# A change to a kernel

A Trainium2 kernel in raw Bass. Each change is traced through the code before it is run; then its result is given, and at the end why.

## The inputs

From the reference program:

~~~python
kernel_name = 'mk_flamingo_gated_d4_seqx_r8_2bd6b6'
~~~

The reference program's inputs, by name, type and shape:

~~~text
x: float32 [4, 512, 128]
ctx_1024: float32 [4, 77, 128]
mask_1x1xSxS2_ik0: int32 [1, 1, 512, 77]
g_xattn: float32 [4]
g_ffn: float32 [4]
L0_xattn_Wq: float32 [1024, 128]
L0_xattn_Wk: float32 [1024, 128]
L0_xattn_Wv: float32 [1024, 128]
L0_xattn_Wu: float32 [128, 1024]
L0_xattn_bu: float32 [128]
L0_xattn_qn_w: float32 [64]
L0_xattn_qn_b: float32 [64]
L0_xattn_kn_w: float32 [64]
L0_xattn_kn_b: float32 [64]
L0_ffn_W1: float32 [128, 512]
L0_ffn_b1: float32 [512]
L0_ffn_W2: float32 [512, 128]
L0_ffn_b2: float32 [128]
L1_xattn_gamma_media: float32 [128]
L1_xattn_beta_media: float32 [128]
L1_xattn_gamma_lat: float32 [128]
L1_xattn_beta_lat: float32 [128]
L1_xattn_Wq: float32 [128, 1024]
L1_xattn_bq: float32 [1024]
L1_xattn_Wkv: float32 [128, 2048]
L1_xattn_bkv: float32 [2048]
L1_xattn_Wo: float32 [1024, 128]
L1_xattn_bo: float32 [128]
L1_ffn_gate_w: float32 [128, 8]
L1_ffn_fc_w: float32 [8, 128, 512]
L1_ffn_proj_w: float32 [8, 512, 128]
L2_xattn_Wq: float32 [128, 128]
L2_xattn_Wkv: float32 [256, 128]
L2_xattn_Wo: float32 [128, 128]
L2_ffn_cn_w1: float32 [128, 128]
L2_ffn_cn_b1: float32 [128]
L2_ffn_cn_w2: float32 [128, 64]
L2_ffn_cn_b2: float32 [64]
L2_ffn_cn_w3: float32 [64, 32]
L2_ffn_cn_b3: float32 [32]
L2_ffn_cn_w4: float32 [32, 1]
L2_ffn_cn_b4: float32 [1]
L2_ffn_gc_w1: float32 [128, 64]
L2_ffn_gc_b1: float32 [64]
L2_ffn_gc_w2: float32 [64, 32]
L2_ffn_gc_b2: float32 [32]
L2_ffn_gc_w3: float32 [32, 1]
L2_ffn_gc_b3: float32 [1]
L2_ffn_adaptive_range: float32 [1]
L3_xattn_wq_w: float32 [128, 128]
L3_xattn_wq_b: float32 [128]
L3_xattn_wk_w: float32 [128, 128]
L3_xattn_wk_b: float32 [128]
L3_xattn_wv_w: float32 [128, 128]
L3_xattn_wv_b: float32 [128]
L3_xattn_wo_w: float32 [128, 128]
L3_xattn_wo_b: float32 [128]
L3_ffn_Wr: float32 [128, 8]
L3_ffn_br: float32 [8]
L3_ffn_W1: float32 [8, 128, 512]
L3_ffn_b1: float32 [8, 512]
L3_ffn_W2: float32 [8, 512, 128]
L3_ffn_b2: float32 [8, 128]
~~~

## The kernel

This version passes the check below. Parts that the changes do not touch are left out, as marked.

~~~python
from contextlib import ExitStack
import numpy as np
import concourse.bass as bass
from concourse import mybir
B, L, D = 4, 512, 128
PAIRS, NS = 2, 2
NT = L // 128
KEYS = 77
CHUNKS = 5
ROWS8 = 8 * KEYS
H0, DH0 = 16, 64
H1 = 8
# ... lines 13 to 76 left out
def schedule():
    big, turn, gen = Rotor(S0, S1), Rotor(T0, T1), Rotor(G0, G1)
    wide = Rotor(S0, S1, T0, T1)
    st = []
    def do(kind, *args):
        st.append((kind, args))
    def norm_stats(l, s):
        do("norm_stats", l, s)
    def norm_apply(l, s):
        if l == 2:
            do("norm_again", l, s)
        do("norm_apply", l, s)
        if l in BIASED:
            do("add_bias", l, s)
    def norm(l, s):
        norm_stats(l, s)
        norm_apply(l, s)
    def norm_turn(l, s):
        do("norm_turn", l, s, gen())
# ... lines 96 to 100 left out
    def choosing(l, s):
        return {0: (lambda: norm_stats(l, s),), 1: (lambda: norm_apply(l, s),), 2: (lambda: norm_turn(l, s),),
                3: (lambda: do("split_tokens", l, s), lambda: do("logits", l, s, gen()), lambda: gates(l, s, 0)),
                4: (lambda: gates(l, s, 1),), 5: (lambda: gates(l, s, 2),)}
    def small_attention(l, between={}):
        units = [(s, hf, t) for s in range(NS) for t in range(NT) for hf in range(2)]
        n, late, slots = len(units), 5, {}
        lag = 3 if l == 0 else 2
        for k in range(n + late):
            for step in between.get(k, ()) if k < n else ():
                step()
            if k < n:
                slot = big()
                do("scores", l, *units[k], slot)
                do("less_max", l, *units[k], slot, k)
                slots[k] = slot
            if 1 <= k < n + 1:
                do("exp", l, *units[k - 1], slots[k - 1], k - 1)
            if l == 0 and 1 <= k < n + 1:
                do("normalise", l, *units[k - 1], k - 1)
            if k == 8 + late - (l == 0):
                norm_stats(l + 1, 0)
            if k == 9 + late - (l == 0):
                norm_apply(l + 1, 0)
            if k >= 5 and k % 2 and l:
                s, _, t = units[k - 4]
                do("turn_heads", l, s, t, gen())
            if l and k >= late and (k - late) % 2:
                s, _, t = units[k - late]
                do("project_tile", l, s, t, gen())
            if lag < k < n + lag + 1 and l:
                do("mix_values", l, *units[k - lag - 1], k - lag - 1, gen())
            if lag < k < n + lag + 1 and not l and (k - lag - 1) % 2:
                s, _, t = units[k - lag - 1]
                do("mix_tile", s, t, k - lag - 1, gen())
            for step in between.get(k, ()) if k >= n else ():
                step()
            if lag <= k < n + lag:
                for r in range(2):
                    do("turn_probs", l, *units[k - lag], k - lag, r, turn())
# ... lines 141 to 146 left out
    for n in range(len(tiles) + 2):
        if n < len(tiles):
            slot = big()
            do("queries0", *tiles[n], slot)
        if n == 0:
            norm_turn(0, 0)
        if n == 3:
            norm_stats(0, 1)
        if n == 4:
            norm_apply(0, 1)
        if n == 5:
            norm_turn(0, 1)
# ... lines 159 to 162 left out
        if n >= 2:
            for h in range(2):
                do("turn_queries", *tiles[n - 2], n - 2, h, turn())
        if n < len(tiles):
            do("head_root", *tiles[n])
        if 6 <= n < 10:
            do("values0", (n - 6) // 2, n % 2, gen(), gen())
        before = slot
    for s in range(NS):
        do("media_norm", s)
    small_attention(0, {2: (lambda: do("media_turn", 0, gen()), lambda: do("media_turn", 1, gen())),
                        16: (lambda: norm_turn(1, 0),), 17: (lambda: hidden(1, 0, 0, 0),), 18: (lambda: hidden(1, 0, 0, 1),),
                        19: (lambda: hidden(1, 0, 0, 2),), 20: (lambda: hidden(1, 0, 0, 3),)})
    norm(1, 1)
    do("ffn_out", 0, gen())
    norm(2, 0)
    norm_turn(1, 1)
    hidden(1, 1, 0)
    do("ffn_out", 1, gen())
# ... lines 182 to 185 left out
    def rows_step(m):
# ... lines 187 to 191 left out
        if m >= 2:
            do("row_out", s, m - 2, TILES3 * s + m - 2, gen())
# ... lines 194 to 197 left out
    norm_turn(2, 0)
    for step in values1(0):
        do(*step, gen())
    do("shifts1", 0, gen())
    do("queries1", 0, 0, gen())
    for k in range(n + 5):
        if k < n:
            do("scores1", *units[k], big())
            do("softmax1", *units[k], k, st[-1][1][-1])
        if k == 3:
            norm_stats(2, 1)
        if k == 4:
            norm_apply(2, 1)
        if k == half // 4 + 1:
            do("norm_turn", 2, 1, spare(k))
# ... lines 213 to 216 left out
        if k == half + 9:
            norm_stats(3, 0)
        if k == half + 10:
            norm_apply(3, 0)
# ... lines 221 to 224 left out
        if 2 <= k < n + 2:
            for r in range(2):
                do("turn_probs1", *units[k - 2], k - 2, r, turn())
        if k == half + 12:
            do("norm_turn", 3, 0, spare(k))
# ... lines 230 to 236 left out
        if k == n + 4:
            do("heads_out", 1, G0)
            norm_stats(3, 1)
            norm_apply(3, 1)
        if n + 2 <= k < n + 4:
            rows_step(k - n - 2)
    def moe(l, s, between={}):
        for e in range(E + 1):
            if s == 0 and e == 0:
                do("split_tokens", l, 0)
            if e + 1 < E and in_parts(l, s, e + 1):
                do("split_weights", l, s, e + 1)
            if s == 0 and e == E - 1:
                do("split_weights", l, 1, 0)
            if e < E and (s or e > 1):
                hidden(l, s, e)
            for step in between.get(e, ()):
                step()
            if e in (2, 3) and l == 7:
                do(("turn_gates", "gate_bias")[e - 2], s, gen())
            if e:
                do("expert_out", l, s, e - 1, gen())
    between = {5: (lambda: norm_turn(3, 1),), 6: (lambda: do("logits", 3, 1, gen()), lambda: gates(3, 1, 0)),
               7: (lambda: gates(3, 1, 1), lambda: gates(3, 1, 2)),
               9: (lambda: do("places", 1, gen()), lambda: do("rows_out", 1)),
               13: (lambda: do("sum_columns", 0), lambda: do("sum_columns", 1)),
               16: (lambda: do("project_context", 4, 0, gen(), big()),),
               17: (lambda: do("project_context", 4, 1, gen(), big()), lambda: do("load_rows", 1),
                    lambda: do("rows_back", 0)),
               28: (lambda: do("combine", 0), lambda: norm_stats(4, 0)), 29: (lambda: norm_apply(4, 0),),
               31: (lambda: norm_turn(4, 0),), 33: (lambda: do("project_queries", 4, 0, turn(), turn()),)}
    for m in range(2, NS * (TILES3 + 2)):
        for step in between.get(m, ()):
            step()
        rows_step(m)
    twists = {}
    def cycle(s, n):
        c, stage = n // 5, n % 5
        if stage == 4:
            twists[s] = gen()
            do("cycle", s, c, 4, 0, twists[s])
        for half in range(2):
            if stage < 4:
                do("cycle", s, c, stage, half, wide())
            else:
                do("couple", s, c, half, twists[s])
    small_attention(4, {0: (lambda: do("rows_back", 1),), 6: (lambda: do("combine", 1), lambda: norm_stats(4, 1)),
                        7: (lambda: norm_apply(4, 1),), 8: (lambda: norm_turn(4, 1), lambda: do("project_queries", 4, 1, turn(), turn())),
                        15: (lambda: norm_turn(5, 0),), 17: (lambda: cycle(0, 0), lambda: do("global_net", 0, 0, gen())),
                        18: (lambda: cycle(0, 1), lambda: do("global_net", 0, 1, gen())),
                        19: (lambda: cycle(0, 2), lambda: do("global_net", 0, 2, gen())),
                        20: (lambda: do("global_net", 0, 3, None), lambda: cycle(0, 3))})
    late = 7
    for n in range(4, 15 + late):
        if n < 15:
            cycle(0, n)
        if n == 4:
            norm_stats(5, 1)
        if n == 5:
# ... lines 296 to 301 stand in the diff
            cycle(1, n - late)
        if n == 16:
            norm_stats(6, 0)
        if n == 17:
            norm_apply(6, 0)
        if 0 <= n - late < 4:
            do("global_net", 1, n - late, gen() if n - late < 3 else None)
# ... lines 309 to 319 stand in the diff
                        19: (lambda: gates(7, 0, 2), lambda: hidden(7, 0, 1, 1, 2)),
                        20: (lambda: hidden(7, 0, 1, 3),)})
    moe(7, 0, choosing(7, 1))
    moe(7, 1)
    return st
def program(nc, dram, known):
    steps = schedule()
    it = [0]
    signals = {}
    with ExitStack() as ctx:
        def sb(name, shape, dt=F32):
            return ctx.enter_context(nc.sbuf_tensor(name, shape, dt))
        def signal(name, order=None, credit=0):
            signals[name] = Signal(ctx.enter_context(nc.semaphore(name)), known, it, name, order, credit)
            return signals[name]
        W = {}
        group_of = {}
        group_tiles = {}
        for gname, parts in W_GROUPS:
            cols, total = columns(parts)
            group_tiles[gname] = sb("w_" + gname, [128, total])
            for name, (a, n) in cols.items():
                W[name] = group_tiles[gname][:, a:a + n]
                group_of[name] = gname
        vcols, nv = columns(VECS)
        vec = sb("vec", [128, nv])
        rcols, nr = columns(ROWS)
        rows = sb("rows", [E, nr])
        def V(name, i=0, p=128):
            a = vcols[name][0] + i
            return vec[0:p, a:a + 1]
        def R(name, p=1):
            a, n = rcols[name]
            return rows[0:p, a:a + n]
        ident = W["ident"]
        half_power = sb("half_power", [128, 16])
        eps = sb("eps", [128, 1])
        mask = sb("mask", [128, NT * KEYS], I32)
        barred = sb("barred", [128, NT, 4 * KEYS], mybir.dt.float32r)
        ident_r = sb("ident_r", [128, 128], mybir.dt.float32r)
        moe = sb("moe", [128, 8192])
        centre = sb("centre", [128, 16])
        scaled = sb("scaled", [128, 16])
        gates_t = sb("gates_t", [128, 8])
        x = sb("x", [128, NS, NT, 128])
        ctx_pad = sb("ctx_pad", [128, NS, 2 * PAD + KEYS])
        mix0 = sb("mix0", [128, H0, 128])
# ... lines 367 to 388 left out
        kh = sb("kh", [128, 2, L])
# ... lines 390 to 404 left out
        rot, cur = [qh, kh], kh
# ... lines 406 to 413 left out
        kbd = [arenaD[:, 1280 * s:1280 * s + 16 * KEYS].rearrange("p (h k) -> p h k", h=16) for s in range(NS)]
# ... lines 415 to 463 left out
        dve_step = signal("dve_step")
# ... lines 465 to 484 left out
        less_ready = signal("less_ready")
        gate_exp = signal("gate_exp")
        chosen_ready = signal("chosen_ready")
        placed = signal("placed")
        held_pool = signal("held_pool")
        cleared = signal("cleared")
        scattered = [signal(f"scattered_{s}") for s in range(NS)]
        rows_in = [[signal(f"rows_in_{s}_{h}") for h in range(2)] for s in range(NS)]
        weights_in = [signal(f"weights_in_{b}") for b in range(NB3)]
        rows_sent = [[signal(f"rows_sent_{s}_{g}") for g in range(3)] for s in range(NS)]
        rows_known = signal("rows_known")
        gathered = [signal(f"gathered_{s}") for s in range(NS)]
        high_part = signal("high_part")
        low_part = signal("low_part")
        gate_ready = signal("gate_ready")
        rotated = signal("rotated")
        heads_ready = signal("heads_ready")
        mean_ready = signal("mean_ready")
        coup_ready = signal("coup_ready")
        def unknown(signal, event):
            assert "total" not in known["filled_0"], event
            return signal.at(*event)
        def weights_there(n):
            loads = len(range(n % NB3, len(ROWS3), NB3))
            return weights_in[n % NB3].sem, it[0] * 16 * loads + 16 * (n // NB3 + 1)
        def group_sent(s, g):
            return rows_sent[s][g].sem, it[0] * 16 + 16
        def tensor_did(*event):
            for i in range(6):
                if (it[0],) + event in known[f"filled_{i}"]:
                    return filled[i].at(*event)
            return unknown(filled[0], event)
        def reader_did(*event):
            for i in range(6):
                if (it[0],) + event in known[f"filled_{i}"]:
                    return free[i].at(*event)
            return unknown(free[0], event)
        def need(eng, *names):
            for g in sorted({group_of[n] for n in names}):
                eng.wait_ge(loaded[g].sem, 16)
        def ctxT(s, a=0, n=KEYS):
            return ctx_pad[:, s, PAD + a:PAD + a + n]
        def by_pool(l, k):
            return l == 0 and k % 2 == 1
        def by_head(l, k):
            return False
        def parts_free(eng, l, s, e):
            n = PARTED.index((l, s, e))
            if n >= 2 and PARTED[n - 2][0] == l:
                eng.wait_ge(*tensor_did("hid", *PARTED[n - 2], FT - 1))
        def load_rows(eng, s):
            eng.wait_ge(scattered[s].sem, it[0] * 128 + 128)
            for h, (a, b) in enumerate(((0, 3), (3, TILES3))):
                eng.dma_start(xg[s][:, 128 * a:128 * b].rearrange("p (j d) -> p j d", d=128),
                              dram[f"rows{s}"][128 * a:128 * b, :].rearrange("(j p) d -> p j d", p=128)).then_inc(rows_in[s][h].sem, 16)
        NSMALL = 3
        block = ctx.enter_context(nc.Block())
        @block.sync
        def _(sp):
            def load_x(s, at):
                sp.dma_start(x[:, s, :, :].rearrange("p t d -> p (t d)"), dram["x"][:, bass.ds(at * (NS * L) + s * L, L)])\
                    .then_inc(loaded_x[s].sem, 16)
            def load_context(at):
                sp.dma_start(ctx_pad[:, :, PAD:PAD + KEYS],
                             dram["ctxT"][:, bass.ds(at * (NS * KEYS), NS * KEYS)].rearrange("p (s k) -> p s k", s=NS))\
                    .then_inc(loaded_ctx.sem, 16)
                sp.dma_start(ctx_rows[:].rearrange("p s d -> p (s d)"),
                             dram["ctx"][:, bass.ds(at * (NS * 128), NS * 128)]).then_inc(loaded_ctx.sem, 16)
            def pair_moves(pair, last):
                it[0] = pair
                sp.wait_ge(*tensor_did("proj", 0, 1, NT - 1))
                for n, (s, j) in enumerate(ROWS3):
                    if j == 0:
                        sp.wait_ge(*placed.at(s))
                    if n >= NB3:
                        sp.wait_ge(*tensor_did("ro", n - NB3))
                    expert = sp.value_load(expert_at[0:1, s, j:j + 1], min_val=0, max_val=E - 1)
                    sp.dma_start(moe_rows[n % NB3], dram["w_moe1"][:, bass.ds(expert * 1024, 1024)]).then_inc(weights_in[n % NB3].sem, 16)
                    if n == NB3 - 1:
                        load_rows(sp, 0)
                sp.wait_ge(*tensor_did("ro", len(ROWS3) - 1))
                sp.dma_start(moe[:], dram["w_moe3"]).then_inc(loaded_moe.sem, 16)
                if not last:
                    sp.wait_ge(*tensor_did("val", 6, 1))
                    load_context(pair + 1)
                for s in range(NS):
                    sp.wait_ge(*reader_did("out", 7, s, E - 1))
                    sp.dma_start(dram["out"][:, bass.ds(pair * (NS * L) + s * L, L)],
                                 x[:, s, :, :].rearrange("p t d -> p (t d)")).then_inc(stored[s].sem, 16)
                    if not last:
                        sp.wait_ge(stored[s].sem, pair * 16 + 16)
                        load_x(s, pair + 1)
            load_x(0, 0)
            load_context(0)
            sp.dma_start(vec[:], dram["vec"]).then_inc(loaded_small.sem, 16)
            sp.dma_start(rows[:], dram["rows"]).then_inc(loaded_small.sem, 16)
            sp.dma_start(mask[:], dram["mask"]).then_inc(loaded_small.sem, 16)
            for i in range(3):
                sp.dma_start(moe[:, 2048 * i:2048 * i + 2048], dram[f"w_folds{i}"]).then_inc(loaded_folds[i].sem, 16)
            load_x(1, 0)
# ... lines 585 to 593 left out
        def _(pe):
# ... lines 595 to 634 left out
            def norm_turn(l, s, i):
                pe.wait_ge(*xn_ready.at(l, s))
                take(i)
                for t in range(NT):
                    last = tr(slot(i, 128, at=128 * t), xn[:, s, t, :], 128)
                last.then_inc(*filled[i].mark("norm", l, s))
# ... lines 641 to 673 left out
            def scores(l, s, hf, t, i):
# ... lines 675 to 685 left out
                else:
                    for r in range(2):
                        h = 4 * (2 * hf + r)
                        last = mm(slot(i, 4 * KEYS, at=512 * r), rot[s][:, 0, t * 128:(t + 1) * 128],
                                  kbd[s][:, h:h + 4, :].rearrange("p j k -> p (j k)"), stop=l == 4, shared=l == 6)
# ... lines 691 to 828 left out
            def places(s, i):
# ... lines 830 to 834 left out
                for t in range(NT):
                    c = chosen[:, E * t:E * t + E]
                    if t < NT - 1:
                        mm(slot(i, E * (NT - 1 - t), at=E * (t + 1)).rearrange("p (r e) -> p r e", e=E), W["ones"],
                           c.unsqueeze(1).broadcast_to([128, NT - 1 - t, E]), start=False, stop=t == NT - 2, shared=True)
# ... lines 840 to 842 left out
            def row_turn(s, j, n, i):
                pe.wait_ge(rows_in[s][int(j >= 3)].sem, it[0] * 16 + 16)
                take(i)
                tr(slot(i, 128), xg[s][:, 128 * j:128 * j + 128], 128).then_inc(*filled[i].mark("rt", n))
            def row_hidden(s, j, n, i):
                pe.wait_ge(*weights_there(n))
                read(i, "rt", n)
# ... lines 850 to 872 left out
            def project_context(l, s, i, n):
# ... lines 874 to 885 left out
            def project_queries(l, s, j, k):
# ... lines 887 to 903 left out
            def cycle(s, c, stage, half, i):
                src, q = (xnT if c == 0 else cur)[:, s, :], slice(256 * half, 256 * half + 256)
                if stage == 0 and c:
                    pe.wait_ge(*coup_ready.at(s, c - 1, half))
                if stage == 0 and not c:
                    read(i, "norm", 5, s)
                if stage in (1, 2, 3):
                    read(i, "cy", s, c, stage - 1, half)
                take(i)
                if stage == 0:
                    last = mm(slot(i, 256), W["cw1"], src[:, q])
                elif stage == 4:
                    last = mm(slot(i, L), W["twist"], src)
                else:
                    last = mm(slot(i, 256), W[("cw2", "cw3", "cw4")[stage - 1]], net[:, 4 * s + stage - 1, q])
                last.then_inc(*filled[i].mark("cy", s, c, stage, half))
            def cycle_out(s, i):
# ... lines 921 to 925 left out
            parts = dict(norm_turn=norm_turn, values0=values0, queries0=queries0, turn_queries=turn_queries,
# ... lines 927 to 930 left out
                         turn_gates=turn_gates, gate_bias=gate_bias, project_context=project_context, project_queries=project_queries, global_net=global_net,
                         places=places, row_turn=row_turn, row_hidden=row_hidden, row_out=row_out,
                         cycle=cycle, cycle_out=cycle_out)
# ... lines 934 to 944 left out
        def _(act):
            def f(out, in_, func, **kw):
                return nc.scalar.activation(out, in_, func, **kw)
            def norm_turn(l, s, i):
                act.wait_ge(*filled[i].at("norm", l, s))
                if l == 2:
                    last = f(xnT[:, s, :], slot(i, L), ACT.Identity, scale=V("gl"), bias=V("bl"))
                else:
                    last = f(xnT[:, s, :], slot(i, L), ACT.Copy)
                last.then_inc(*free[i].mark("norm", l, s))
            def repeat_context(s):
# ... lines 956 to 958 left out
                f(ctx_again[:, s, 0:ROWS8].rearrange("p (h k) -> p h k", h=8), c.unsqueeze(1).broadcast_to([128, 8, KEYS]),
# ... lines 960 to 1032 left out
            def row_turn(s, j, n, i):
                act.wait_ge(*filled[i].at("rt", n))
                f(xgT[n % 2], slot(i, 128), ACT.Copy).then_inc(*free[i].mark("rt", n))
# ... lines 1036 to 1094 left out
            def cycle(s, c, stage, half, i):
                if stage == 4:
                    return
                q = slice(256 * half, 256 * half + 256)
                act.wait_ge(*filled[i].at("cy", s, c, stage, half))
                if stage == 3 and c:
                    act.wait_ge(*coup_ready.at(s, c - 1, half))
                if stage < 3:
                    last = f(net[:, 4 * s + stage, q], slot(i, 256), ACT.Gelu, bias=V(("cb1", "cb2", "cb3")[stage]))
                else:
                    last = f(net[:, 4 * s + 3, q], slot(i, 256), ACT.Tanh, scale=0.5, bias=scaled[:, 10:11])
                last.then_inc(*free[i].mark("cy", s, c, stage, half))
            parts = dict(norm_turn=norm_turn, repeat_context=repeat_context, head_norm=head_norm, head_root=head_root,
# ... lines 1108 to 1110 left out
                         send_rows=send_rows, load_rows=take_rows,
                         values1=values1, queries1=queries1, softmax1=softmax1,
                         turn_probs1=turn_probs1, gates=gates, global_net=global_net, cycle=cycle)
            def load(*groups):
                for g in groups:
                    act.dma_start(group_tiles[g][:], dram["w_" + g]).then_inc(loaded[g].sem, 16)
            load("first", "second")
            act.wait_ge(loaded_small.sem, 16 * NSMALL)
            load("rest0", "l2", "l3")
            a = vcols["g"][0]
            f(gates_t[:, :], vec[:, a:a + 8], ACT.Tanh).then_inc(gates_tanh.sem, 1)
            act.wait_ge(consts_ready.sem, 6)
            for g in range(2):
                act.wait_ge(folded.sem, g + 1)
                for r in range(2):
                    f(mix0[:, 8 * g:8 * g + 8, :].rearrange("p (m r) e -> p m r e", r=2)[:, :, r, :],
                      psum[:, 512 * (2 * g + r):512 * (2 * g + r) + 512].rearrange("p (m e) -> p m e", m=4), ACT.Copy)\
                        .then_inc(fold_kept.sem, 1)
            act.wait_ge(folded.sem, 3)
            for n in range(2):
                f(mix1[:, 4 * n:4 * n + 4, :].rearrange("p m e -> p (m e)"), psum[:, 2048 + 512 * n:2560 + 512 * n], ACT.Copy)\
                    .then_inc(fold_kept.sem, 1)
            act.wait_ge(folded.sem, 5)
            f(cross1[:, 0:4, :].rearrange("p h c -> p (h c)"), slot(G1), ACT.Copy, scale=-float(128 ** -0.5)).then_inc(fold_kept.sem, 1)
            act.wait_ge(folded.sem, 6)
            f(cross1[:, 4:8, :].rearrange("p h c -> p (h c)"), psum[:, 0:512], ACT.Copy, scale=-float(128 ** -0.5)).then_inc(fold_kept.sem, 1)
            act.wait_ge(fold_kept.sem, 8)
            for i in (S0, S1, T0, T1, G1):
                act.sem_inc(free[i].sem, 1)
            for pair in range(PAIRS):
                it[0] = pair
                for kind, args in steps:
                    if kind in parts:
                        parts[kind](*args)
            it[0] = 0
        @block.gpsimd
        def _(pool):
            def norm_stats(l, s, again=False):
                pool.wait_ge(*var_ready.at(l, s, again))
                nc.gpsimd.tensor_tensor(rs[:, s, int(again), :], ve[:, s, int(again), :], half_power[:, 0:NT], ALU.pow)\
                    .then_inc(*rstd_ready.mark(l, s, again))
            def norm_again(l, s):
                norm_stats(l, s, True)
            def clear_keys0(s):
                if s == 1:
                    pool.wait_ge(folded.sem, 6)
                nc.gpsimd.memset(kbd0_flat[s], 0.0).then_inc(*kbd0_clear.mark(s))
            def project_context(l, s, i, n):
                need(pool, "block")
                pool.wait_ge(*reader_did("kv", l, s))
                nc.gpsimd.tensor_tensor(kbd[s], rot[s][:, 1, 0:KEYS].unsqueeze(1).broadcast_to([128, 16, KEYS]),
                                        W["block"].unsqueeze(2).broadcast_to([128, 16, KEYS]), ALU.mult)\
                    .then_inc(*heads_ready.mark(l, s))
            def sum_columns(s):
                for g in range(2):
                    last = nc.gpsimd.tensor_copy(vsum[s][:, :, g, 64:72], own_head)
                last.then_inc(*sums_set.mark(s))
            def add_bias(l, s):
                pool.wait_ge(*xn_ready.at(l, s))
                nc.gpsimd.tensor_tensor(x[:, s, :, :], x[:, s, :, :],
                                        gbias[:, BIASED.index(l), :].unsqueeze(1).broadcast_to([128, NT, 128]), ALU.add)\
                    .then_inc(*bias_added.mark(l, s))
            def rows_out(s):
                pool.wait_ge(*rows_known.at(s))
                pool.wait_ge(cleared.sem, 16 * NS)
                pool.sem_inc(held_pool.sem, 1)
                for n in range(2 * NT):
                    nc.gpsimd.indirect_dma_start(dram[f"rows{s}"], bass.IndirectOffsetOnAxis(ap=row_at[:, s, n:n + 1], axis=0),
                                                 xn[:, s, n % NT, :], None).then_inc(scattered[s].sem, 16)
            def rows_back(s):
                for g in range(3):
                    pool.wait_ge(*group_sent(s, g))
                pool.sem_inc(held_pool.sem, 1)
                for n in range(2 * NT):
                    nc.gpsimd.indirect_dma_start(back[s][:, 128 * n:128 * n + 128], None, dram[f"outs{s}"],
                                                 bass.IndirectOffsetOnAxis(ap=row_at[:, s, n:n + 1], axis=0)).then_inc(gathered[s].sem, 16)
            def media_norm(s):
                pool.wait_ge(*mvar_ready.at(s))
                nc.gpsimd.tensor_tensor(mmv[:, s, 3:4], mmv[:, s, 2:3], half_power[0:KEYS, 0:1], ALU.pow)\
                    .then_inc(*mrstd_ready.mark(s))
            def less_max(l, s, hf, t, i, k):
                if by_pool(l, k):
                    pool.wait_ge(*unit_max.at(l, s, hf, t))
                    pr = unit_probs[k % 4].rearrange("p (h k) -> p h k", h=8)
                    nc.gpsimd.tensor_tensor(pr, pr, nmax[:, k % 4, :].unsqueeze(2).broadcast_to([128, 8, KEYS]), ALU.add)\
                        .then_inc(*less_ready.mark(l, s, hf, t))
            def normalise(l, s, hf, t, k):
                pool.wait_ge(*rsum_ready.at(l, s, hf, t))
                pr = unit_probs[k % 4].rearrange("p (h k) -> p h k", h=8)
                nc.gpsimd.tensor_tensor(pr, pr, rsum[:, k % 4, 1, :].unsqueeze(2).broadcast_to([128, 8, KEYS]), ALU.mult)\
                    .then_inc(*probs_ready.mark(l, s, hf, t))
            parts = dict(norm_stats=norm_stats, norm_again=norm_again, media_norm=media_norm, add_bias=add_bias,
                         rows_out=rows_out, rows_back=rows_back,
                         normalise=normalise, less_max=less_max, clear_keys0=clear_keys0, sum_columns=sum_columns, project_context=project_context)
            pool.memset(half_power[:], -0.5).then_inc(consts_ready.sem, 1)
            pool.memset(ctx_pad[:, :, 0:PAD], 0.0)
            pool.memset(ctx_pad[:, :, PAD + KEYS:], 0.0).then_inc(consts_ready.sem, 1)
            pool.wait_ge(consts_ready.sem, 6)
            for pair in range(PAIRS):
                it[0] = pair
                for kind, args in steps:
# ... lines 1212 to 1215 left out
        def _(dve):
# ... lines 1217 to 1222 left out
            def norm_stats(l, s):
                if l == 0:
                    dve.wait_ge(loaded_x[s].sem, it[0] * 16 + 16)
                if l % 2:
                    dve.wait_ge(*stats_ready.at(l, s, NT - 1))
                else:
                    for t in range(NT):
                        last = v.bn_stats(stat[:, s, t, :], x[:, s, t, :])
                    link(last)
                dve.sem_inc(held_dve.sem, 1)
                for t in range(NT):
                    last = v.bn_aggr(mv[:, s, t, :], stat[:, s, t, :])
                link(last)
                v.tensor_scalar(ve[:, s, 0, :], mv[:, s, :, 1], EPS, None, ALU.add)\
                    .then_inc(*var_ready.mark(l, s, False))
# ... lines 1238 to 1243 left out
            def norm_apply(l, s):
                r = 0
                dve.wait_ge(*rstd_ready.at(l, s, l == 2))
                if l == 2:
                    link(v.tensor_tensor(rs[:, s, 2, :], rs[:, s, 0, :], rs[:, s, 1, :], ALU.mult))
                    r = 2
                for t in range(NT):
                    last = v.tensor_scalar(xn[:, s, t, :], x[:, s, t, :], mv[:, s, t, 0:1], rs[:, s, r, t:t + 1],
                                           ALU.subtract, ALU.mult)
                last.then_inc(*xn_ready.mark(l, s))
# ... lines 1254 to 1268 left out
            def head_scale(s, k, n, i):
# ... lines 1270 to 1274 left out
                v.tensor_tensor(qn[0:p, n % 2, :].rearrange("p (h d) -> p h d", h=16),
                                slot(i, 1024, p).rearrange("p (h d) -> p h d", h=16),
                                hn[0:p, 2 + 2 * (n % 2), :].unsqueeze(2).broadcast_to([p, 16, DH0]), ALU.mult)\
                    .then_inc(*free[i].mark("q0", s, k))
            def less_max(l, s, hf, t, i, k):
# ... lines 1280 to 1286 left out
                if not by_head(l, k) and not by_pool(l, k):
                    dve.wait_ge(*unit_max.at(l, s, hf, t))
                    nm = nmax[:, k % 4, :].rearrange("p (r j) -> p r j", r=2).unsqueeze(3).broadcast_to([128, 2, 4, KEYS])
# ... lines 1290 to 1296 left out
            def mix_values(l, s, hf, t, k, i):
                dve.wait_ge(*filled[i].at("pv", l, s, hf, t))
                link(v.reciprocal(rsum[:, k % 4, 1, :], slot(i, 8, at=64)))
                v.tensor_tensor(xn[:, s, t, 64 * hf:64 * hf + 64].rearrange("p (h d) -> p h d", h=8),
                                slot(i, 64).rearrange("p (h d) -> p h d", h=8),
                                rsum[:, k % 4, 1, :].unsqueeze(2).broadcast_to([128, 8, 8]), ALU.mult)\
# ... lines 1303 to 1327 left out
            def cycle_out(s, i):
# ... lines 1329 to 1343 left out
            def shifts1(s, i):
                dve.wait_ge(*filled[i].at("shift", s))
                v.tensor_tensor(shift1[:, s, :, :], slot(i, NT * H1).rearrange("p (t h) -> p t h", t=NT),
                                turns1[:, 2, :].unsqueeze(1).broadcast_to([128, NT, H1]), ALU.add).then_inc(*free[i].mark("shift", s))
                dve.wait_ge(*free[i].at("shift", s))
            def softmax1(s, h, t, k, i):
                dve.wait_ge(*filled[i].at("s1", s, h, t))
                dve.sem_inc(held_dve.sem, 1)
                v.tensor_tensor_reduce(row_probs[k % 4], slot(i, 589), shift1[:, s, t, h:h + 1].broadcast_to([128, 589]),
# ... lines 1353 to 1366 left out
            def logits(l, s, i):
# ... lines 1368 to 1371 left out
                if l == 7:
                    a = vcols["br3"][0]
                    link(v.tensor_tensor(out, lg, vec[:, a:a + E].unsqueeze(1).broadcast_to([128, NT, E]), ALU.add))
                    lg = out
                link(v.tensor_reduce(mx, lg, AX, ALU.max, negate=True))
                v.tensor_tensor(out, lg, mx.unsqueeze(2).broadcast_to([128, NT, E]), ALU.add).then_inc(*free[i].mark("logits", l, s))
            def gates(l, s, part):
                te = "p (t e) -> p t e"
                p3 = gt[:, s, 3, :].rearrange(te, t=NT)
                by_j = gt[:, s, 3, :].rearrange(te, t=NT).unsqueeze(2).broadcast_to([128, NT, E, E])
                by_e = gt[:, s, 3, :].rearrange(te, t=NT).unsqueeze(3).broadcast_to([128, NT, E, E])
# ... lines 1383 to 1387 left out
                if part == 0:
# ... lines 1389 to 1392 left out
                    link(v.tensor_tensor(p3, gt[:, s, 1, :].rearrange(te, t=NT),
                                         gt[:, s, 2, NT:2 * NT].unsqueeze(2).broadcast_to([128, NT, E]), ALU.mult))
                elif part == 1:
                    v.tensor_tensor(c[0], by_j, by_e, ALU.is_gt)
                    link(v.tensor_tensor(c[1], by_j, by_e, ALU.is_equal))
                    tri = W["before"].rearrange("p (e j) -> p e j", e=E).unsqueeze(1).broadcast_to([128, NT, E, E])
                    link(v.tensor_tensor(c[1], c[1], tri, ALU.mult))
                    link(v.tensor_tensor(c[0], c[0], c[1], ALU.add))
                else:
                    link(v.tensor_reduce(rank, c[0], AX, ALU.add))
                    if l == 3:
# ... lines 1404 to 1407 left out
                        link(v.scalar_tensor_tensor(out, tmp, gates_t[:, l:l + 1],
                                                    gt[:, s, 2, NT:2 * NT].unsqueeze(2).broadcast_to([128, NT, E]),
# ... lines 1410 to 1429 left out
            def places(s, i):
# ... lines 1431 to 1444 left out
                for n in range(2):
                    ins = v.tensor_tensor(picked[2 + n], taken[n], weighed, ALU.mult)
                link(ins)
                for n in range(2):
                    ins = v.tensor_reduce(plc[:, s, 48 + 4 * n:52 + 4 * n], picked[2 + n], AX, ALU.add)
                dve.wait_ge(*filled[i].at("pl", s))
                link(v.tensor_tensor(by_step, slot(i, E, at=NT * E).unsqueeze(2).broadcast_to([128, E, 4]),
                                     vec[:, steps_at:steps_at + 4].unsqueeze(1).broadcast_to([128, E, 4]), ALU.is_gt))
                link(v.tensor_reduce(tiles_of, by_step, AX, ALU.add))
                link(v.tensor_tensor(by_expert, tri, tiles_of.unsqueeze(1).broadcast_to([128, E, E]), ALU.mult))
                link(v.tensor_reduce(first, by_expert, AX, ALU.add))
                v.scalar_tensor_tensor(at, first.unsqueeze(1).broadcast_to([128, NT, E]), 128.0,
                                       slot(i, NT * E).rearrange(te, t=NT), ALU.mult, ALU.add).then_inc(*free[i].mark("pl", s))
                link(v.tensor_tensor(last, first, tiles_of, ALU.add))
                dve.wait_ge(*free[i].at("pl", s))
                for n in range(2):
                    ins = v.tensor_tensor(picked[n], taken[n], at, ALU.mult)
                link(ins)
                for n in range(2):
                    ins = v.tensor_reduce(rows[:, 4 * n:4 * n + 4], picked[n], AX, ALU.add)
                link(ins)
                v.tensor_copy(row_at[:, s, :], rows).then_inc(*rows_known.mark(s))
                link(v.tensor_tensor(by_tile, last.unsqueeze(1).broadcast_to([128, 16, E]),
                                     vec[:, places_at:places_at + 16].unsqueeze(2).broadcast_to([128, 16, E]), ALU.is_le))
                link(v.tensor_reduce(owner, by_tile, AX, ALU.add))
                v.tensor_scalar(expert_at[:, s, :], owner, float(E - 1), None, ALU.min).then_inc(*placed.mark(s))
            def row_out(s, j, n, i):
                if s == 1 and j in (6, 12):
                    dve.wait_ge(*group_sent(0, j // 6 - 1))
                dve.wait_ge(*filled[i].at("ro", n))
                a = 128 * sent_at(s, j)
                v.tensor_copy(sent_rows[:, a:a + 128], slot(i, 128)).then_inc(*free[i].mark("ro", n))
            def combine(s):
                dve.wait_ge(gathered[s].sem, it[0] * 128 + 128)
                for n in range(2 * NT):
                    ins = v.scalar_tensor_tensor(x[:, s, n % NT, :], back[s][:, 128 * n:128 * n + 128], plc[:, s, 48 + n:49 + n],
                                                 x[:, s, n % NT, :], ALU.mult, ALU.add)
                    if n % NT == NT - 1:
                        link(ins)
            def turn_gates(s, i):
                dve.wait_ge(*filled[i].at("gT", s))
                v.tensor_copy(gT[:, :], slot(i, 512, E)).then_inc(*free[i].mark("gT", s))
            def gate_bias(s, i):
                dve.wait_ge(*filled[i].at("gb", s))
                xs = x[:, s, :, :].rearrange("p t d -> p (t d)")
                v.tensor_tensor(xs, slot(i, L), xs, ALU.add).then_inc(*free[i].mark("gb", s))
                dve.wait_ge(*free[i].at("gb", s))
            def project_context(l, s, i, n):
                dve.wait_ge(*filled[i].at("kv", l, s))
                rt = rot[s]
                kk = rt[:, 1, 0:KEYS]
                if l == 4:
                    v.tensor_tensor(kk, slot(i, KEYS), W["cos"][:, 0:KEYS], ALU.mult)
                    link(v.tensor_tensor(rt[:, 1, 128:128 + KEYS], slot(i, KEYS, at=KEYS), W["sin"][:, 0:KEYS], ALU.mult))
                    v.tensor_tensor(kk, kk, rt[:, 1, 128:128 + KEYS], ALU.add).then_inc(*free[i].mark("kv", l, s))
                else:
                    v.tensor_scalar(kk, slot(i, KEYS), V("kb3"), None, ALU.add).then_inc(*free[i].mark("kv", l, s))
                dve.wait_ge(*filled[n].at("val", l, s))
                for g in range(2):
                    last = v.tensor_tensor(
                        vsum[s][:, :, g, 0:64].rearrange("p c (h d) -> p c h d", h=8),
                        slot(n, 640).rearrange("p (c n) -> p c n", c=CHUNKS)[:, :, 64 * g:64 * g + 64]
                        .rearrange("p c (h d) -> p c h d", h=8),
                        own_head.unsqueeze(3).broadcast_to([128, CHUNKS, 8, 8]), ALU.mult)
                last.then_inc(*free[n].mark("val", l, s))
            def project_queries(l, s, j, k):
                rt = rot[s]
                dve.wait_ge(*filled[j].at("q", l, s))
                if l == 4:
                    v.tensor_tensor(rt[:, 0, :], slot(j, L), W["cos"], ALU.mult).then_inc(*free[j].mark("q", l, s))
                    dve.wait_ge(*filled[k].at("qr", l, s))
                    dve.wait_ge(*free[j].at("q", l, s))
                    dve.wait_ge(*heads_ready.at(l, s))
                    v.tensor_tensor(rt[:, 1, :], slot(k, L), W["sin"], ALU.mult).then_inc(*free[k].mark("qr", l, s))
                    dve.wait_ge(*free[k].at("qr", l, s))
                    v.tensor_tensor(rt[:, 0, :], rt[:, 0, :], rt[:, 1, :], ALU.add).then_inc(*rotated.mark(l, s))
                else:
                    v.tensor_scalar(rt[:, 0, :], slot(j, L), V("qb3"), float(8 ** -0.5), ALU.add, ALU.mult)\
                        .then_inc(*free[j].mark("q", l, s))
            def global_net(s, part, i):
                if part == 0:
                    dve.wait_ge(*reader_did("norm", 5, s))
                    link(v.tensor_reduce(gl[:, s, 4:5], xnT[:, s, :], AX, ALU.add))
                    v.tensor_scalar(gl[:, s, 0:1], gl[:, s, 4:5], 1.0 / L, None, ALU.mult).then_inc(*mean_ready.mark(s))
                if part == 3:
                    dve.wait_ge(*reader_did("g", s, 2))
                    link(v.tensor_scalar(gl[:, s, 5:6], gl[:, s, 3:4], scaled[:, 12:13], 0.1, ALU.mult, ALU.add))
            def couple(s, c, half, i):
                q = slice(256 * half, 256 * half + 256)
                src = (xnT if c == 0 else cur)[:, s, q]
                th = net[:, 4 * s + 3, q]
                dve.wait_ge(*reader_did("cy", s, c, 3, half))
                link(v.tensor_scalar(th, th, scaled[:, 13:14], gl[:, s, 5:6], ALU.mult, ALU.add))
                dve.wait_ge(*filled[i].at("cy", s, c, 4, 0))
                last = v.tensor_tensor(th, slot(i, 256, at=256 * half), th, ALU.mult)
                if half == 0:
                    link(last)
                else:
                    last.then_inc(*free[i].mark("cy", s, c, 4, 0))
                    dve.wait_ge(*free[i].at("cy", s, c, 4, 0))
                v.tensor_tensor(cur[:, s, q], src, th, ALU.add).then_inc(*coup_ready.mark(s, c, half))
            parts = dict(norm_stats=norm_stats, norm_again=norm_again, norm_apply=norm_apply, media_norm=media_norm,
                         head_norm=head_norm, head_scale=head_scale, less_max=less_max, normalise=normalise,
                         mix_values=mix_values, mix_tile=mix_tile, heads_out=heads_out, project_tile=project_tile, ffn_out=ffn_out, cycle_out=cycle_out, expert_out=expert_out,
# ... lines 1549 to 1552 left out
                         project_context=project_context, project_queries=project_queries,
# ... lines 1554 to 1557 left out
            v.tensor_scalar(barred[:, :, :].rearrange("p t (j k) -> p t j k", j=4),
                            mask[:, :].rearrange("p (t k) -> p t k", t=NT).unsqueeze(2).broadcast_to([128, NT, 4, KEYS]),
# ... lines 1560 to 1570 left out
            for n, w in enumerate(("wk0", "wq0")):
# ... lines 1572 to 1577 left out
                v.tensor_tensor(w3, w3, centre[:].unsqueeze(2).broadcast_to([128, 16, DH0]), ALU.add)\
# ... lines 1579 to 1582 left out
            v.tensor_copy(bv1[:, :, :], vec[:, a:a + 8].unsqueeze(2).broadcast_to([128, 8, 128]))
            a = vcols["bq1"][0]
            v.tensor_copy(bq1[:, :, :], vec[:, a:a + 8].unsqueeze(2).broadcast_to([128, 8, 128])).then_inc(spread.sem, 1)
# ... lines 1586 to 1610 left out
def kernel(**inputs):
# ... lines 1612 to 1639 left out
    before = _np.broadcast_to((_np.arange(8)[None, :] < _np.arange(8)[:, None]).astype(_np.float32).reshape(1, 64), (128, 64))
# ... lines 1641 to 1709 left out
~~~

## The check

Each version is built for the chip and then run in the instruction-level simulator with its race detector on. The run must end, and the outputs must be finite and agree with the reference within bounds. A version can fail by a data race, a semaphore race, a deadlock, NaN or inf, wrong values, a read of memory that it has not written, or a refusal by the build. The simulator fills memory that was never written with NaN and refuses most reads of bytes that still belong to an earlier tile.

## Change 1, to the kernel above

~~~diff
--- before.py
+++ after.py
@@ -296,6 +296,8 @@
             norm_apply(5, 1)
         if n == 6:
             norm_turn(5, 1)
+        if n in (9, 13):
+            do("project_context", 6, n // 13, gen(), big())
         if n == 15:
             do("cycle_out", 0, gen())
         if n >= late:
@@ -309,11 +311,10 @@
         if n == 19:
             norm_turn(6, 0)
         if n == 20:
-            do("project_context", 6, 0, gen(), big())
             do("project_queries", 6, 0, turn(), turn())
     small_attention(6, {1: (lambda: do("cycle_out", 1, gen()),), 2: (lambda: norm_stats(6, 1),),
                         3: (lambda: norm_apply(6, 1),), 5: (lambda: norm_turn(6, 1),),
-                        6: (lambda: do("project_context", 6, 1, gen(), big()), lambda: do("project_queries", 6, 1, gen(), turn())),
+                        6: (lambda: do("project_queries", 6, 1, gen(), turn()),),
                         15: (lambda: norm_turn(7, 0),), 16: (lambda: hidden(7, 0, 0, 0, 1), lambda: do("logits", 7, 0, gen())),
                         17: (lambda: gates(7, 0, 0), lambda: hidden(7, 0, 0, 2)),
                         18: (lambda: gates(7, 0, 1), lambda: hidden(7, 0, 0, 3), lambda: hidden(7, 0, 1, 0)),
~~~

### Trace

1. Diff, in order.
   - Hunk 1: in the `for n in range(4, 15 + late)` loop, `project_context` for layer 6 is issued at n = 9 (s = 0) and n = 13 (`13 // 13` = 1, s = 1). Each takes one `gen()` slot and one `big()` slot. It touches `rot[s][:, 1, 0:77]`, `kbd[s]`, `vsum[s]`, and the `kv`/`val` and `heads_ready` events.
   - Hunk 2: the s = 0 call at n = 20 is removed, its `project_queries` stays. The s = 1 call is removed from k = 6 of `small_attention(6, ...)`, its `project_queries` stays.

2. Operands. The instructions are the same ones as before, only moved: DVE reads PSUM and writes SBUF, and Pool reads and writes SBUF only. No new shape arises.

3. Slots. Do the extra `gen()` and `big()` draws collide with the `wide` and twist draws? The twist slot is stored in `twists[s]` and drawn once, and every user goes through `take(i)` and a `free[i].mark`. From n = 13: kv takes one G slot, the n = 14 twist of `cycle(0, 14)` the other, and `cycle_out` at n = 15 the first again. Reuse in `cycle` passes through `take`. The bodies of `take` and of PE's `project_context` are left out; nothing printed breaks here.

4. s = 0 at n = 9. DVE writes `kk = rt[:, 1, 0:KEYS]` with `rt = rot[0]` = `qh`. The printed cycle code reads and writes `cur`, which is `kh`, so it does not touch `qh`. The later layer-6 `project_queries` writes `rt[:, 0, :]`, another row. Pool's `kbd[0]` write waits `reader_did("kv", 6, 0)`, whose chain passes a PE matmul issued after the layer-4 score matmuls; the Trainium skill's TensorE page says matmuls complete in program order. What else lies in `arenaD` is in lines left out. The s = 0 move shows no printed conflict.

5. s = 1 at n = 13. Which bytes are `rot[1][:, 1, 0:77]`? `rot, cur = [qh, kh], kh`, with `kh` of shape `[128, 2, L]`. So they are `kh[:, 1, 0:77]`, which is `cur[:, 1, 0:77]`: the coupling state of s = 1.

6. Is that state live at n = 13? The loop calls `cycle(1, n - late)` with late = 7.
   - n = 7: stage 0 of c = 0, reading `xnT`.
   - n = 11: index 4, c = 0 stage 4; `couple` writes `cur[:, 1, q]` for both halves.
   - n = 12: index 5, c = 1 stage 0; PE reads `cur`.
   - n = 13: index 6, c = 1 stage 1; `project_context(6, 1)` precedes it in the body.
   - n = 16: index 9, c = 1 stage 4; PE's `W["twist"]` matmul reads `cur[:, 1, :]`, and `couple` reads it as `src` and writes it back.
   - n = 21: index 14, the last couple of c = 2.
   The state is live throughout. Formerly the call came at k = 6, after `cycle_out(1)` at k = 1.

7. Effect on values: DVE at n = 13 replaces columns 0 to 76 with keys plus `kb3`. The twist and the `ADD` at n = 16 then use keys in place of the state, so finite wrong values follow for s = 1.

8. Does anything order the accesses to these bytes? DVE's key write follows the n = 12 PE reads, because it waits on the later kv matmul. The n = 16 twist follows the key write, since `cycle_out` at n = 15 reuses the kv slot.
   The remaining reader is Pool: `tensor_tensor(kbd[1], rot[1][:, 1, 0:KEYS]...)` reads after `reader_did("kv", 6, 1)` and signals `heads_ready`. DVE writes the same columns at n = 16: `v.tensor_tensor(cur[:, s, q], src, th, ALU.add)` with q = 0:256.

9. Does DVE wait on Pool before that write? In `couple` it waits for `reader_did("cy", ...)` (ACT), `filled` (PE), its own `link` steps and its own `free`. In the layer-6 branches, `project_context` waits only for PE, and `project_queries` has its `heads_ready` wait only under `l == 4`. The next Pool-to-DVE link is `rstd_ready` for `norm_stats(6, 0)` at n = 16, applied at n = 17, both after the cycle call. PE and ACT work printed between n = 13 and 16 waits on no Pool event. Nothing orders Pool's read before DVE's overwrite.

10. The early `val` for (6, 1) lets `load_context(pair + 1)` start sooner; that load still waits for `tensor_did("val", 6, 1)`, the last layer-6 context matmul.

11. Weighing: the s = 1 move lands on live `cur`. The Pool read against the DVE write at n = 16 is unordered, so the race detector should stop the run there. The corrupted state would otherwise give wrong values at the comparison, which comes later. The forecast is a data race, with wrong values second.

Verdict before the run: it fails with a data race (chance of passing: 3 in 100).

### Result

The version failed with a data race.

~~~text
RaceCondition: Single-core race (core 0)
WRITE(kh) without proper synchronization with prior op READ(kh) which is Pool instruction #96, but this WRITE is only synchronized with Pool instructions through #94.
Prior Instruction I-12712 :  PL TensorTensor wait:S[free_4]>=83 out=[dt.float32@arenaD_set+1280:[[5120, 128], [1, 1232]]] in=[dt.float32@kh_set+512:[[1024, 128], [0, 16], [1, 77]], dt.float32@w_l2_set+2656:[[3000, 128], [1, 16], [0, 77]]] op=AluOpType.mult  update:S[heads_ready]++1
Current Instruction I-14550 : DVE TensorTensor wait:S[dve_step]>=204 out=[dt.float32@kh_set+512:[[1024, 128], [1, 256]]] in=[dt.float32@kh_set+512:[[1024, 128], [1, 256]], dt.float32@arenaA_set+3584:[[5120, 128], [1, 256]]] op=AluOpType.add  update:S[coup_ready]++1
~~~

## Trying a fix

Steps 5, 8 and 9 found it: Pool's I-12712 reads 77 columns at `kh_set+512`, that is `rot[1][:, 1, 0:KEYS]`, while DVE's I-14550 writes 256 columns there, synchronized through Pool #94 only. The state is live too, so the keys need bytes outside `kh`; unused columns of `qh` row 1 keep both calls early.

~~~diff
--- before.py
+++ after.py
@@ -1160,5 +1160,7 @@
                 need(pool, "block")
                 pool.wait_ge(*reader_did("kv", l, s))
-                nc.gpsimd.tensor_tensor(kbd[s], rot[s][:, 1, 0:KEYS].unsqueeze(1).broadcast_to([128, 16, KEYS]),
+                at = 128 * s if l == 6 else 0
+                kk = rot[0 if l == 6 else s][:, 1, at:at + KEYS]
+                nc.gpsimd.tensor_tensor(kbd[s], kk.unsqueeze(1).broadcast_to([128, 16, KEYS]),
                                         W["block"].unsqueeze(2).broadcast_to([128, 16, KEYS]), ALU.mult)\
                     .then_inc(*heads_ready.mark(l, s))
@@ -1494,5 +1496,6 @@
                 dve.wait_ge(*filled[i].at("kv", l, s))
                 rt = rot[s]
-                kk = rt[:, 1, 0:KEYS]
+                at = 128 * s if l == 6 else 0
+                kk = rot[0 if l == 6 else s][:, 1, at:at + KEYS]
                 if l == 4:
                     v.tensor_tensor(kk, slot(i, KEYS), W["cos"][:, 0:KEYS], ALU.mult)
~~~

Layer 6 keys for s = 1 go to `qh[:, 1, 128:205]`, apart from those of s = 0 in 0:77 and from row 0, which takes the queries. The coupling then keeps its state and no longer shares bytes with Pool's read. Layer 4 is unchanged and no memory is added. The risks are a left-out user of those `qh` columns, or of `arenaD` under the early `kbd[1]` write; a pass is more likely than not. Chance of passing: 82 in 100.

The patched version passed the check.

The patched version passed, so the run bears out the new place for the s = 1 keys; it was not run on a chip. It cures both race and overwrite, adds no wait and gives up neither early call. That `qh[:, 1, 128:205]` is unused there, as the patch assumes, is likely: it rests partly on left-out lines. Another place to mend is the n = 13 call, which could go back behind `cycle_out(1)` at the cost of that half of the change.

## Why change 1 failed

The deciding rule is the message's own: a write needs synchronization with an earlier read of the same bytes by another engine. `couple` waits on PE, ACT and its own `dve_step` and `free`, never on `heads_ready`.

Before the change these lines were protected by place: the call came at k = 6, after `cycle_out(1)` at k = 1, when `cur` was no longer needed.

A chip would be harmed: the code alone overwrites live state whatever the timing, and the Trainium skill's big-picture page calls unsynced access to the same memory a real hazard.

The trace in hindsight. The forecast before the run was right, by the real cause; steps 5, 6 and 9 decide it and hold. Step 3 and the twist ordering in step 8 rest on the left-out body of `take`; step 9's "Nothing orders" also covers left-out PE lines, and the message settles it. Step 7's wrong values were not reached in the failing run; the patched version removes their source, since the s = 1 keys no longer lie in `cur`.

To carry over. When a step is moved earlier, check each buffer it writes for aliases still live at the new place, and whether the next writer of those bytes is ordered, by its own wait or through a chain of waits, after every read of the moved step's output.
